# A change to a kernel

A Trainium2 kernel in raw Bass. Each change is traced through the code before it is run; then its result is given, and at the end why.

## The inputs

From the reference program:

~~~python
kernel_name = 'mk_decoder_postln_d2_seqx_r4_aec3b8'
~~~

The reference program's inputs, by name, type and shape:

~~~text
x: float32 [32, 128, 256]
ctx_1024: float32 [32, 128, 256]
mask_BxS2_bk0: bool [32, 128]
L0_attn_a_param: float32 [256]
L0_attn_w_in: float32 [8, 32, 32]
L0_attn_b_in: float32 [8, 32]
L0_attn_w_a: float32 [8, 32, 32]
L0_attn_b_a: float32 [8, 32]
L0_xattn_Wq: float32 [256, 256]
L0_xattn_Wk: float32 [256, 256]
L0_xattn_Wv: float32 [256, 256]
L0_ffn_wg: float32 [256, 8]
L0_ffn_w1: float32 [8, 256, 1024]
L0_ffn_b1: float32 [8, 1024]
L0_ffn_w2: float32 [8, 1024, 256]
L0_ffn_b2: float32 [8, 256]
L1_attn_wq: float32 [256, 2, 128]
L1_attn_wk: float32 [256, 2, 128]
L1_attn_wv: float32 [256, 2, 128]
L1_attn_wo: float32 [2, 128, 256]
L1_xattn_Wq: float32 [256, 256]
L1_xattn_bq: float32 [256]
L1_xattn_Wk: float32 [256, 256]
L1_xattn_bk: float32 [256]
L1_xattn_Wv: float32 [256, 256]
L1_xattn_bv: float32 [256]
L1_xattn_Wo: float32 [256, 256]
L1_xattn_bo: float32 [256]
L1_ffn_hasher_w: float32 [32, 256]
L1_ffn_keys: float32 [64, 32]
L1_ffn_values_down: float32 [64, 256, 32]
L1_ffn_values_up: float32 [64, 32, 256]
L1_ffn_scale: float32 [1]
~~~

## The kernel

This version passes the check below. Parts that the changes do not touch are left out, as marked.

~~~python
from contextlib import ExitStack
import numpy as np
import concourse.bass as bass
from concourse import mybir
F32 = mybir.dt.float32
BF16 = mybir.dt.bfloat16
F32R = mybir.dt.float32r
I32 = mybir.dt.int32
U8 = mybir.dt.uint8
ALU = mybir.AluOpType
ACT = mybir.ActivationFunctionType
AX = mybir.AxisListType.X
P = 128
B, S, D = 32, 128, 256
NC_ = D // P
UB = 2
T = UB * S
UNITS = B // UB
# ... lines 19 to 29 left out
def constants():
    f = np.float32
    pos = np.arange(S, dtype=f)
    half = D // 2
# ... lines 34 to 51 left out
    def row(a):
# ... lines 53 to 73 left out
    at, parts, where = 0, [], {}
# ... lines 75 to 81 left out
        self.nc, self.start, self.tile, self.size, self.at = nc, start, tile, size, 0
    def reset(self, at=0):
        self.at = at
    def take(self, shape, rounded=None):
        n = int(np.prod(shape[1:]))
        if rounded:
            self.at = -(-self.at // 8) * 8
        assert self.at + n <= self.size, (self.at + n, self.size)
        self.at += n
        if rounded:
            return self.view(rounded, self.at - n, shape)
        return self.shaped(self.tile[:, self.at - n:self.at], shape)
# ... lines 94 to 107 left out
        self.fixed = isinstance(i, int)
# ... lines 109 to 116 left out
    def back(self, k):
        return Unit(self.i, self.c - k, self.m)
    def at(self, k, count):
        u = self.back(k)
        return u if not u.fixed or 0 <= u.n < count else None
def pipelined(eng, count, lag, step, unroll=2, peel=0, first=0, tail=None):
# ... lines 123 to 131 left out
def done(eng, sem, u, per=1):
    if u.fixed and u.n < 0:
        return
    eng.wait_ge(sem, (u.n + 1) * per)
def landed(eng, sems, u, per=1):
    if u.fixed and u.n < 0:
        return
    eng.wait_ge(sems[u.p], (u.div(2) + 1) * (16 * per))
# ... lines 140 to 143 left out
def decoder(nc, a, where, out):
    ctx = ExitStack()
    with ctx:
        def sb(name, shape, dt=F32):
            return ctx.enter_context(nc.sbuf_tensor(name, shape, dt))
# ... lines 149 to 154 left out
        psum = ctx.enter_context(nc.psum_tensor("psum", [P, 8, 512], F32))
        def bank(k):
            return psum[:, k, :]
# ... lines 158 to 176 left out
        ident = table("ident")
# ... lines 178 to 181 left out
        w.update({n: sb(n, [P, NC_, D]) for n in ("L1_xattn_Wq", "L1_xattn_Wo")})
        w_route = sb("w_route", [P, NC_, E0])
        w_hash = sb("w_hash", [P, NC_, PD])
        w_keys = sb("w_keys", [PD, NE1])
        VEC_ROWS = 10 + E0 * HID0 // P
        vec_rows = sb("vec_rows", [VEC_ROWS, P])
        vec = sb("vec", [P, VEC_ROWS])
        V_A, V_BIN, V_BQ, V_BK, V_B1 = 0, 2, 6, 8, 10
        hgate_b = sb("hgate_b", [P, 4])
        sp_tmp = sb("sp_tmp", [P, 3, NC_])
        ndecay = sb("ndecay", [P, NC_])
        pdecay = sb("pdecay", [P, NC_])
        kb_par = sb("kb_par", [P, 2, NC_])
        bv2_b = sb("bv2_b", [P, UB * D])
        bo_b = sb("bo_b", [P, D])
        b2_b = arena_w.take([P, E0, D])
        scale_b = sb("scale_b", [P, 1])
        ARENA_X, ARENA_Y = 23040, 14464
        arena_x = Arena(nc, -(-nc.sbuf_base // 32) * 32, sb("arena_x", [P, ARENA_X]), ARENA_X)
        arena_y = Arena(nc, -(-nc.sbuf_base // 32) * 32, sb("arena_y", [P, ARENA_Y]), ARENA_Y)
        mask_in = sb("mask_in", [B, S], U8)
        mask_f = sb("mask_f", [B, S])
        mask_key = sb("mask_key", [P, B])
        mask_one = sb("mask_one", [P, P], BF16)
        ident_bf = sb("ident_bf", [P, P], BF16)
        causal_bf = sb("causal_bf", [P, P], BF16)
        wait_cell = sb("wait_cell", [1, 2])
        minus_half = sb("minus_half", [P, UB, 1])
        logits = sb("logits", [P, B, E0])
        gates = sb("gates", [P, TOP0, B])
        slot_g = sb("slot_g", [P, TOP0, B], I32)
        slot_row = sb("slot_row", [P, SLOTS // P], I32)
# ... lines 214 to 221 left out
        at = 0
# ... lines 223 to 229 left out
        for g, name in enumerate(("L0_attn_w_in", "L0_attn_w_a")):
            for h in range(D // BW):
                c, r = divmod(h, P // BW)
# ... lines 233 to 236 left out
        loads.append((mask_in[:, :], a["mask"]))
# ... lines 238 to 242 left out
        for name in ("L1_xattn_Wq", "L1_xattn_Wk", "L1_xattn_Wv", "L1_xattn_Wo"):
# ... lines 244 to 301 left out
        def setup_scalar(act):
# ... lines 303 to 306 left out
            nc.scalar.activation(sp_tmp[:, 0, :], vec[:, V_A:V_A + 2], ACT.Abs).then_inc(s_act_setup, 1)
# ... lines 308 to 310 left out
            nc.scalar.activation(sp_tmp[:, 2, :], sp_tmp[:, 1, :], ACT.Ln, bias=1.0).then_inc(s_act_setup, 1)
        def setup_tensor(pe):
            pe.wait_ge(s_const, 16 * N_EARLY)
            nc.tensor.transpose(bank(7)[:, 0:VEC_ROWS], vec_rows[:, :],
                                ident[0:VEC_ROWS, 0:VEC_ROWS]).then_inc(s_vecT, 1)
            pe.wait_ge(s_maskf, 1)
            nc.tensor.transpose(bank(6)[:, 0:B], mask_f[:, :], ident[0:B, 0:B]).then_inc(s_maskT, 1)
        def setup_vector(dve):
# ... lines 319 to 321 left out
            nc.vector.tensor_copy(vec[:, :], bank(7)[:, 0:VEC_ROWS]).then_inc(s_vec, 1)
            dve.wait_ge(s_vec, 1)
            nc.vector.tensor_scalar(hgate_b[:, :], vec[:, V_BIN:V_BIN + 4], 0.5, None, ALU.mult).then_inc(s_setup, 1)
# ... lines 325 to 335 left out
            nc.vector.memset(mask_one[:, :], -BIG).then_inc(s_setup, 1)
            nc.vector.tensor_copy(ident_bf[:, :], ident).then_inc(s_setup, 1)
# ... lines 338 to 376 left out
        def rstd(pool, u, stats, sems):
            s_st, s_ag, s_rs, s_out = sems
            done(pool, s_ag, u)
            nc.gpsimd.tensor_tensor(stats[:, :, 8:9], stats[:, :, 9:10], minus_half[:, :, :], ALU.pow).then_inc(s_rs, 1)
        def to_feature(dst, src):
            for c in range(NC_):
                for b in range(UB):
                    ins = nc.tensor.transpose(dst[:, c * T + b * S:c * T + (b + 1) * S],
                                              src[:, b, c * P:(c + 1) * P], ident)
            return ins
        def project_features(dst, name, src):
            for m in range(NC_):
                for c in range(NC_):
                    ins = nc.tensor.matmul(dst[:, m * T:(m + 1) * T], w[name][:, c, m * P:(m + 1) * P],
                                           src[:, c, :], start=(c == 0), stop=(c == NC_ - 1))
            return ins
        def project_rows(dst, name, src):
            for b in range(UB):
                for c in range(NC_):
                    ins = nc.tensor.matmul(dst[:, b * D:(b + 1) * D], src[:, c, b * S:(b + 1) * S],
                                           w[name][:, c, :], start=(c == 0), stop=(c == NC_ - 1))
            return ins
        def chunks(ap):
            return ap.rearrange("p (c t) -> p c t", c=NC_)
# ... lines 401 to 408 left out
        def matmul_split(dst, left, right, start, stop):
            for k, (a_, b_) in enumerate(((0, 0), (0, 1), (1, 0))):
                ins = nc.tensor.matmul(dst, left[a_], right[b_], start=start and k == 0, stop=stop and k == 2,
                                       skip_group_check=True)
# ... lines 413 to 440 left out
        a_qp, a_qr, a_kt, a_kr, a_sc, a_r2 = (sem("a_" + n) for n in ("qp", "qr", "kt", "kr", "sc", "r2"))
# ... lines 442 to 473 left out
        def a_tensor(pe):
# ... lines 475 to 483 left out
            def step(t):
# ... lines 485 to 515 left out
                if u4:
# ... lines 517 to 520 left out
                    project(bank(5), "L0_xattn_Wk", A["cF"][:, u4.p], par=True).then_inc(a_k, 1)
# ... lines 522 to 525 left out
                        ins = nc.tensor.matmul(bank(6)[:, b * D:(b + 1) * D], A["sc"][:, u5.p, b, :],
                                               A["v"][:, u5.p, b, :], start=True, stop=True)
                    ins.then_inc(a_ret, 1)
                if u4:
                    done(pe, a_x1F, u4)
                    done(pe, a_qp, u4.back(1), 2)
                    project(bank(4), "L0_xattn_Wq", A["x1F"][:, u4.p], par=True).then_inc(a_q, 1)
                if u6:
                    done(pe, a_x2, u6)
                    done(pe, a_x2F, u6.back(1))
                    to_feature(bank(0), A["x2"][:, u6.p]).then_inc(aT_x2, 1)
                if u3:
                    done(pe, a_x1, u3)
                    to_feature(bank(1), A["x1"][:, u3.p]).then_inc(aT_x1, 1)
# ... lines 540 to 557 left out
                if u3:
# ... lines 559 to 561 left out
                    to_feature(bank(3), A["cx"][:, u3.p]).then_inc(aT_c, 1)
                if u0:
                    landed(pe, a_in, u0)
                    done(pe, a_thx, u0.back(1))
                    to_feature(bank(2), A["x"][:, u0.p]).then_inc(aT_x, 1)
# ... lines 567 to 572 left out
        def a_scalar(act):
            act.wait_ge(s_setup, N_DECAY)
            act.wait_ge(a_init, 2)
            def step(t):
# ... lines 577 to 584 left out
                if u1:
                    done(act, a_gate, u1)
                    for c in range(NC_):
                        ins = nc.scalar.activation(A["tha"][:, u1.p, c, :], bank(3)[:, c * T:(c + 1) * T], ACT.Tanh,
                                                   bias=hgate_b[:, 2 + c:3 + c], scale=0.5)
                    ins.then_inc(a_tha, 1)
                    done(act, a_g1, u1.back(2))
                    for c in range(NC_):
                        ins = nc.scalar.activation(A["thx"][:, u1.p, c, :], bank(2)[:, c * T:(c + 1) * T], ACT.Tanh,
                                                   bias=hgate_b[:, c:c + 1], scale=0.5)
# ... lines 595 to 598 left out
                    for c in range(NC_):
                        ins = nc.scalar.activation(A["a"][:, u1.p, c, :], A["tha"][:, u1.p, c, :], ACT.Exp,
                                                   bias=ndecay[:, c:c + 1], scale=ndecay[:, c:c + 1])
                    ins.then_inc(a_dec, 1)
                    done(act, a_u, u1.back(2))
                    for c in range(NC_):
                        ins = nc.scalar.activation(seq(A["inv"][:, u1.p, c, :])[:, :, 1:S],
                                                   seq(A["tha"][:, u1.p, c, :])[:, :, 0:S - 1], ACT.Exp,
                                                   bias=pdecay[:, c:c + 1], scale=pdecay[:, c:c + 1])
                    ins.then_inc(a_inv, 1)
                if u6:
                    done(act, aT_x2, u6)
                    done(act, a_logit, u6.back(2))
                    nc.scalar.activation(A["x2F"][:, u6.p], chunks(bank(0)), ACT.Copy).then_inc(a_x2F, 1)
                if u3:
                    done(act, aT_x1, u3)
                    done(act, a_q, u3.back(2))
                    nc.scalar.activation(A["x1F"][:, u3.p], chunks(bank(1)), ACT.Copy).then_inc(a_x1F, 1)
                if u6:
                    done(act, a_logit, u6)
                    nc.scalar.activation(logits[:, bass.ds(u6.n * UB, UB), :],
                                         bank(7)[:, 256:256 + UB * E0].rearrange("p (b e) -> p b e", e=E0),
                                         ACT.Copy).then_inc(a_lg, 1)
# ... lines 622 to 671 left out
                    nc.vector.tensor_tensor(A["sc"][:, u5.p], bank(7)[:, 0:UB * S].rearrange("p (b s) -> p b s", b=UB),
                                            bc("decay_t", UB), ALU.mult).then_inc(a_sc, 1)
# ... lines 674 to 854 left out
            nc.tensor.matmul(bank(0), table("before"), oh, start=True, stop=True)
# ... lines 856 to 891 left out
            def step(u):
                done(act, kv_p, u)
                landed4(act, kv_st, u.back(4))
                nc.scalar.activation(KV["kv"][:, u.c % 4, 0], bank(2 + 2 * u.p), ACT.Copy).then_inc(kv_s, 1)
                nc.scalar.activation(KV["kv"][:, u.c % 4, 1], bank(3 + 2 * u.p), ACT.Copy).then_inc(kv_s, 1)
# ... lines 897 to 903 left out
            def step(t):
                u0, u2 = t.at(0, KV_FIRST), t.at(2, KV_FIRST)
                if u0 and u0.n >= 4:
                    kv_load(sp, u0)
                if u2:
                    done(sp, kv_s, u2, 2)
                    sp.dma_start(kv_d[u2.n], KV["kv"][:, u2.c % 4]).then_inc(kv_st[u2.c % 4], 16)
# ... lines 911 to 963 left out
            def step(t):
                v = t.back(-2)
                if t.c % 2 == 0 and not (t.fixed and not 2 <= t.n < TILES - 2):
                    done(sp, m_yp, t.back(1))
                    m_weights(sp, v)
                u = t.at(2, TILES)
                if u:
                    done(sp, m_y, u, 2)
                    sp.dma_start(y_t[u.n], M["y"][:, u.p]).then_inc(m_st[u.p], 16)
# ... lines 973 to 1014 left out
        def m_scalar(act):
            def step(t):
                u = t.at(1, TILES)
                if u:
                    if u.c % 2 == 0:
                        act.wait_ge(m_b1, u.div(2) + 1)
                    for m in range(HC):
# ... lines 1022 to 1026 left out
                        nc.scalar.activation(M["hr"][:, m % 4, :], bank(2 + m % 4), ACT.Relu,
                                             bias=b1_e[:, (u.c // 2) % 2, m:m + 1]).then_inc(m_hs, 1)
                        if m == 0:
                            done(act, m_yp, u.back(1))
                        nc.scalar.activation(M["h"][:, 0, m, :], bank(2 + m % 4), ACT.Relu,
                                             bias=b1_e[:, (u.c // 2) % 2, m:m + 1]).then_inc(m_hh, 1)
                u0 = t.at(0, TILES)
                if u0:
                    done(act, m_T, u0)
                    done(act, m_hp, u0.back(2), HC)
                    for c in range(NC_):
                        nc.scalar.activation(M["xF"][:, u0.p, 0, c, :], bank(c), ACT.Copy).then_inc(m_xh, 1)
# ... lines 1039 to 1124 left out
        c_qt, c_qr, c_kt, c_kr, c_mx, c_sub, c_sum, c_p, c_r4 = (
            sem("c_" + n) for n in ("qt", "qr", "kt", "kr", "mx", "sub", "sum", "p", "r4"))
# ... lines 1127 to 1140 left out
        def kv_rest_tensor(pe):
            for k in range(KV_REST):
# ... lines 1143 to 1145 left out
                project_rows(bank(5 + 2 * (k % 2)), "L1_xattn_Wv", KV["cF_rest"][:, k]).then_inc(kr_p, 1)
            pe.wait_ge(kr_s, 2 * KV_REST)
        def kv_rest_scalar(act):
            for k in range(KV_REST):
                act.wait_ge(kr_p, k + 1)
                landed4(act, kr_st, Unit(0, k - 4, 4))
                for j in range(2):
                    nc.scalar.activation(KV["kv_rest"][:, k % 4, j], bank(4 + 2 * (k % 2) + j),
                                         ACT.Copy).then_inc(kr_s, 1)
                act.wait_ge(kr_s, 2 * (k + 1))
                act.dma_start(kv_d[KV_FIRST + k], KV["kv_rest"][:, k % 4]).then_inc(kr_st[k % 4], 16)
        def c_sync(sp):
            def step(t):
                if t.fixed and t.n < 2:
                    for k in ((0, 1), range(2, KV_REST))[t.n]:
                        kv_rest_load(sp, k)
                u = t.at(0, UNITS)
                if u:
                    done(sp, c_mix, u.back(2), 2)
                    sp.dma_start(C["x2"][:, u.p], x2_u[u.n]).then_inc(c_in[u.p], 16)
                u = t.at(5, UNITS)
                if u:
                    done(sp, c_x4, u)
                    sp.dma_start(x4_u[u.n], C["x4"][:, u.p]).then_inc(c_st[u.p], 16)
                if t.fixed and t.n == 0:
                    sp.dma_start(X["mask_u8"], a["mask"].rearrange("(a b) s -> a (b s)", a=1)
                                 .broadcast_to([P, B * S])).then_inc(x_mask_in, 16)
                if t.fixed and t.n == UNITS:
                    for k in range(4):
                        sp.wait_ge(kr_st[k], 16 * ((KV_REST + 3 - k) // 4))
                    for k in range(E_EARLY):
                        e_load(sp, Unit(0, k, 4))
# ... lines 1178 to 1190 left out
        def ln_result(act, u, src, dst, stats, sems):
            done(act, sems[2], u, 2)
            for b in range(UB):
                ins = nc.scalar.activation(dst[:, b, :], src[:, b, :], ACT.Identity, scale=stats[:, b, 8:9],
                                           bias=stats[:, b, 11:12])
# ... lines 1196 to 1225 left out
        def c_tensor(pe):
# ... lines 1227 to 1235 left out
            def step(t):
                u1, u2, u3 = (t.at(k, UNITS) for k in (2, 3, 4))
                if u1:
                    done(pe, c_x3, u1)
                    done(pe, c_x3F, u1.back(1))
                    to_feature(bank(0), C["x3"][:, u1.c % 4]).then_inc(c_x3T, 1)
# ... lines 1242 to 1250 left out
                if u2:
# ... lines 1252 to 1256 left out
                    nc.tensor.matmul(bank(4), ident_bf[:, :],
                                     causal_bf[:, None, :].broadcast_to([P, UB * H1, S]), start=True, stop=False,
                                     skip_group_check=True)
# ... lines 1260 to 1295 left out
        def c_scalar(act):
            kv_rest_scalar(act)
            def step(t):
                u0, u1, u2, u3, u4 = (t.at(k, UNITS) for k in (1, 2, 3, 4, 5))
                if u1:
                    done(act, c_x3T, u1)
                    done(act, c_v, u1.back(1))
                    nc.scalar.activation(C["x3F"], chunks(bank(0)), ACT.Copy).then_inc(c_x3F, 1)
                if u3:
                    done(act, c_pT, u3)
                    done(act, c_o, u3.back(1))
                    nc.scalar.activation(C["pT"], heads(bank(5)), ACT.Copy).then_inc(c_pTs, 1)
# ... lines 1308 to 1310 left out
                if u1:
                    done(act, c_q, u1)
                    done(act, c_S, u1.back(2))
                    nc.scalar.activation(C["q"][64:P, u1.p], bank(1)[64:P, :].rearrange("p (h t) -> p h t", h=H1),
                                         ACT.Copy).then_inc(c_q2, 1)
                if u3:
                    done(act, c_o, u3)
                    done(act, c_wo, u3.back(1))
                    nc.scalar.activation(C["oF"], chunks(bank(6)), ACT.Copy).then_inc(c_os, 1)
# ... lines 1320 to 1328 left out
                if u1:
                    done(act, c_k, u1)
                    done(act, c_S, u1.back(1))
                    nc.scalar.activation(C["k"][64:P], bank(2)[64:P, :].rearrange("p (h t) -> p h t", h=H1),
                                         ACT.Copy).then_inc(c_k2, 1)
# ... lines 1334 to 1342 left out
                if u1:
                    done(act, c_v, u1)
                    done(act, c_o, u1.back(2))
                    nc.scalar.activation(C["v"][:, u1.p], seqs(bank(3)), ACT.Copy).then_inc(c_vs, 1)
            pipelined(act, UNITS, C_LAG, step, unroll=4)
        def c_vector(dve):
# ... lines 1349 to 1362 left out
            def step(t):
# ... lines 1364 to 1372 left out
                if u0:
                    landed(dve, c_in, u0)
                    landed(dve, c_y, u0, 4)
# ... lines 1376 to 1388 left out
                if u2:
                    done(dve, c_S, u2)
                    nc.vector.tensor_reduce(C["mx"], heads(bank(4)), AX, ALU.max, negate=True).then_inc(c_mx, 1)
                    done(dve, c_mx, u2)
                    done(dve, c_ex, u2.back(1))
                    nc.vector.tensor_scalar(C["less"], C["mx"], 1.0 / P, None, ALU.mult).then_inc(c_sub, 1)
# ... lines 1395 to 1402 left out
                    nc.vector.reciprocal(C["rec"], C["sum"][:, u2.p]).then_inc(c_sum, 1)
            pipelined(dve, UNITS, C_LAG, step, unroll=4)
        add("sync", c_sync)
        add("gpsimd", c_gpsimd)
        add("tensor", c_tensor)
        add("scalar", c_scalar)
        add("vector", c_vector)
        arena_x.reset()
        VW = 2 * HD
        X = {}
        X["x4"] = arena_x.take([P, 2, UB, D])
# ... lines 1414 to 1420 stand in the diff
        X["mx"] = arena_x.take([P, 2, P])
        X["mT"] = arena_x.take([P, 2, P], "x_less_max")
        X["pick"] = arena_x.take([P, 4, P], "x_pick")
        X["xb"] = arena_x.take([P, 4, UB, D])
        X["v"] = arena_x.take([P, 2, UB, NH, VW])
        X["eT"] = arena_x.take([P, 2, NH * S])
        X["aF"] = arena_x.take([P, NC_, T])
        X["x5"] = arena_x.take([P, 2, UB, D])
        X["r"] = arena_x.take([P, UB, D])
        X["rec"] = arena_x.take([P, NC_, S])
        X["half"] = arena_x.take([P, 2, VW])
        x_mask_in, x_mask, x_mkey = sem("x_mask_in"), sem("x_mask"), sem("x_mkey")
        X_st = sb("X_st", [P, UB, 10])
        x_in, x_st = sem2("x_in"), sem2("x_st")
        x_xT, x_q, x_S, x_mxT, x_less, x_pv, x_wo = (
            sem("x_" + n) for n in ("xT", "q", "S", "mxT", "less", "pv", "wo"))
        x_xF, x_qs, x_ks, x_ex, x_mT = (
            sem("x_" + n) for n in ("xF", "qs", "ks", "ex", "mT"))
        x_vs, x_mx, x_rec, x_at, x_r, x_xb, x_one = (
            sem("x_" + n) for n in ("vs", "mx", "rec", "at", "r", "xb", "one"))
        ln5 = [sem("ln5_" + n) for n in ("st", "ag", "rs", "out")]
        x_x5 = ln5[3]
        E_LAG, E_TAIL = 4, 2
        def seq_done(eng, s, u, b, per=1, k=None):
            if u.fixed and u.n < 0:
                return
            if b < 0:
                u, b = u.back(1), b + 2
                if u.fixed and u.n < 0:
                    return
            eng.wait_ge(s, u.n * (2 * per) + (b * per + (per if k is None else k)))
        E_EARLY = 2
        def e_load(sp, u):
            done(sp, x_xb, u.back(2))
            done(sp, x_xT, u.back(2))
            landed(sp, c_st, u)
            sp.dma_start(X["x4"][:, u.p], x4_u[u.n]).then_inc(x_in[u.p], 16)
            done(sp, x_ks, u.back(2), 4)
            done(sp, x_vs, u.back(2))
            sp.dma_start(X["kv"][:, u.p], kv_d[u.n]).then_inc(x_in[u.p], 16)
# ... lines 1461 to 1463 left out
        def e_sync(sp):
            def step(t):
                u = t.at(0, UNITS)
                if u and not (u.fixed and u.n < E_EARLY):
                    e_load(sp, u)
                if t.fixed and t.n == 1:
                    for k in range(2):
                        sp.wait_ge(c_st[k], 16 * per_parity)
                    d_weights(sp)
                u = t.at(4, UNITS)
                if u:
                    e_store(sp, u)
                if t.fixed and t.n == UNITS - 1:
                    d_load(sp, Unit(0, 0, 4))
                    d_load(sp, Unit(0, 1, 4))
            pipelined(sp, UNITS, E_LAG, step, unroll=4, peel=4, tail=E_TAIL)
            e_store(sp, Unit(0, UNITS - 2, 4))
            for part, per in ((x_ks, 4), (x_vs, 1), (x_q, 1), (x_mask, 1), (x_xb, 1)):
                sp.wait_ge(part, UNITS * per)
# ... lines 1483 to 1491 stand in the diff
                    done(pool, x_r, u.back(4))
                    for b in range(UB):
                        ins = nc.gpsimd.tensor_tensor(X["xb"][:, u.c % 4, b, :], X["x4"][:, u.p, b, :], bo_b[:, :],
                                                      ALU.add)
# ... lines 1496 to 1502 stand in the diff
                                          X["mask_u8"][:, bass.ds(u.n * T, T)]).then_inc(x_mask, 1)
                    seq_done(pool, x_ex, u.back(2), 1, 2)
                    done(pool, x_mask, u)
# ... lines 1506 to 1511 stand in the diff
            project_rows(bank(6), "L1_xattn_Wo", X["aF"]).then_inc(x_wo, 1)
        D0, D1 = Unit(0, 0, 4), Unit(0, 1, 4)
        def e_tensor(pe):
# ... lines 1515 to 1555 stand in the diff
                for c in range(NC_):
                    for par in range(2):
                        for kind in range(2):
                            for quad in range(4):
                                at = (4 * quad + 2 * c + par) * S
                                left = (X["v"][:, u.p, b, 8 * c + 2 * quad + par, :], X["half"][:, par, :])[kind]
                                ins = nc.tensor.matmul(
                                    bank(7)[32 * quad:32 * quad + 32, (kind * NC_ + c) * S:(kind * NC_ + c + 1) * S],
# ... lines 1564 to 1571 stand in the diff
                if u1:
# ... lines 1573 to 1628 stand in the diff
                seq_done(act, x_less, u, b, 2, half + 1)
                seq_done(act, x_pv, u.back(1), b)
                nc.scalar.activation(X["eT"][:, b, half * 1024:(half + 1) * 1024].rearrange("p (q n) -> p q n", q=2),
                                     psum[:, 4:6, :], ACT.Exp, scale=HD ** -0.5,
                                     bias=X["mask_key"][:, u.p, b:b + 1]).then_inc(x_ex, 1)
# ... lines 1634 to 1650 stand in the diff
                    d_take_turned(act, D1, 0)
                    d_exp(act, D0)
                    d_high_x5(act, D0)
                    d_take_hash(act, D1, 1)
                    d_take_weights(act, D0)
                    d_take_similar(act, D1)
                if u0:
                    landed(act, x_in, u0, 2)
                    seq_done(act, x_less, u0.back(2), 1, 2)
                    for par, name in enumerate(("even_heads", "odd_heads")):
                        for c in range(NC_):
                            nc.scalar.activation(X["k"][:, u0.p, par, c * T:(c + 1) * T],
# ... lines 1663 to 1686 stand in the diff
            done(dve, x_xb, u)
            done(dve, x_x5, u.back(1))
            nc.vector.tensor_tensor(X["r"], seqs(bank(6)), X["xb"][:, u.c % 4], ALU.add).then_inc(x_r, 1)
            done(dve, x_r, u)
            ln_stats(dve, u, X["r"], X_st, ln5)
        def e_result(dve, u):
            landed(dve, x_st, u.back(2))
            ln_apply(dve, u, X["r"], X["x5"][:, u.p], X_st, ln5)
        def e_vector(dve):
            nc.vector.memset(X["v"].rearrange("p a b h o -> p (a b h o)"), 0.0).then_inc(x_one, 1)
            nc.vector.memset(X["half"].rearrange("p a o -> p (a o)"), 0.0).then_inc(x_one, 1)
            dve.wait_ge(x_one, 2)
            for par in range(2):
                nc.vector.memset(X["half"][:, par, par * HD:(par + 1) * HD], 1.0).then_inc(x_one, 1)
# ... lines 1701 to 1711 stand in the diff
                seq_done(dve, x_at, u, b - 1)
                nc.vector.reciprocal(X["rec"], bank(7)[:, D:2 * D].rearrange("p (c s) -> p c s", c=NC_))\
                    .then_inc(x_rec, 1)
                seq_done(dve, x_rec, u, b)
                nc.vector.tensor_tensor(X["aF"][:, :, b * S:(b + 1) * S],
                                        bank(7)[:, 0:D].rearrange("p (c s) -> p c s", c=NC_), X["rec"],
                                        ALU.mult).then_inc(x_at, 1)
# ... lines 1719 to 1735 stand in the diff
                    choose(dve, D0, 2)
                if u2:
                    normalise(u2, 1)
                if u2 and not u1:
                    d_low_x5(dve, D0)
                if u0:
                    landed(dve, x_in, u0, 2)
                    seq_done(dve, x_pv, u0.back(2), 1)
                    for par in range(2):
                        ins = nc.vector.tensor_tensor(
                            X["v"][:, u0.p].rearrange("p b (i k) o -> p (b i) k o", k=2)[:, :, par,
                                                                                       par * HD:(par + 1) * HD],
                            X["kv"][:, u0.p, 1].rearrange("p (i k d) -> p i k d", k=2, d=HD)[:, :, par, :],
                            bv2_b[:, :].rearrange("p (i k d) -> p i k d", k=2, d=HD)[:, :, par, :], ALU.add)
                    ins.then_inc(x_vs, 1)
# ... lines 1751 to 1802 left out
        wT_d = nc.dram_tensor("wT_d", [UNITS, NE1, T], F32, kind="Internal").ap()
# ... lines 1804 to 1810 left out
        d_va, d_vb, d_vs = (sem("d_" + n) for n in ("va", "vb", "vs"))
# ... lines 1812 to 1837 left out
        def d_spread(sp, u, before):
# ... lines 1839 to 1843 left out
            rows = wT_d[u.n].rearrange("(j q) t -> q j t", q=4)
            for half in range(2):
                if before:
                    slice_done(sp, d_g, before, 4 * half + 3)
                for q in range(4):
                    sp.dma_start(K["w"][32 * q:32 * q + 32, half],
                                 rows[q, None, half * WH:(half + 1) * WH, :].broadcast_to([32, WH, T])
                                 ).then_inc(d_wl[half], 16)
        def d_sync(sp):
            def step(t):
                u0, u1, u2, u3 = (t.at(k, UNITS) for k in range(4))
                if u0:
                    d_load(sp, u0)
                if t.fixed and t.n == 2:
                    e_store(sp, Unit(0, UNITS - 1, 4))
                if u3:
                    done(sp, d_out, u3)
                    sp.dma_start(out_u[u3.n], K["x5"][:, u3.c % 4]).then_inc(d_st[u3.p], 16)
                if u1:
                    d_spread(sp, u1, u2)
# ... lines 1864 to 1867 left out
            def step(t):
                u2, u3 = t.at(2, UNITS), t.at(3, UNITS)
                for s in range(SL):
                    if u2:
                        slice_done(pool, d_gh, u2, s)
                        slice_done(pool, d_up, u2, s - 4)
                        nc.gpsimd.tensor_tensor(K["gP"][:, s % 4, 1], K["g"][:, s % 2],
                                                K["gP"][:, s % 4, 0].bitcast(F32), ALU.subtract).then_inc(d_gl, 1)
                    if s == 1 and t.fixed and t.n == 2:
                        rstd(pool, Unit(0, UNITS - 1, 4), X_st, ln5)
                    if s == 3 and u3:
                        rstd(pool, u3, K_st, ln6)
            pipelined(pool, UNITS, D_LAG, step, unroll=4, first=2)
        def d_turn(pe, u, k):
            landed(pe, d_in, u)
            done(pe, d_xF, u.back(1))
            to_feature(bank(k), K["x5"][:, u.c % 4]).then_inc(d_xT, 1)
        def d_hash(pe, u, k):
            done(pe, d_xF, u)
            if u.fixed and u.n == 1:
                done(pe, d_sims, u.back(1))
            else:
                done(pe, d_wT, u.back(1))
            for c in range(NC_):
                ins = nc.tensor.matmul(bank(k)[0:PD, 0:T], w_hash[:, c, :], K["x5F"][:, u.p, c, :],
                                       start=(c == 0), stop=(c == NC_ - 1))
            ins.then_inc(d_h, 1)
        def d_similar(pe, u):
            done(pe, d_hF, u)
            done(pe, d_sims, u.back(1))
            done(pe, d_wT, u.back(1))
            for b in range(UB):
                ins = nc.tensor.matmul(bank(1)[:, T + b * NE1:T + (b + 1) * NE1],
                                       K["hF"][:, b * S:(b + 1) * S], w_keys[:, :], start=True, stop=True)
            ins.then_inc(d_sim, 1)
        def d_weights_turn(pe, u):
# ... lines 1904 to 1906 left out
            nc.tensor.transpose(bank(1)[:, T + S:T + 2 * S], K["ex"].rearrange("p b e -> p (b e)"),
                                ident).then_inc(d_wTp, 1)
        def d_tensor(pe):
# ... lines 1910 to 1912 left out
            def up(u, s):
                slice_done(pe, d_gl, u, s)
                if u.fixed and u.n == 0 and s == 0:
                    pe.wait_ge(x_r, UNITS)
# ... lines 1917 to 1960 left out
        def d_take_turned(act, u, k):
            done(act, d_xT, u)
            done(act, d_h, u.back(2))
            done(act, d_xl, u.back(2))
            nc.scalar.activation(K["x5F"][:, u.p], chunks(bank(k)), ACT.Copy).then_inc(d_xF, 1)
        def d_take_hash(act, u, k):
            done(act, d_h, u)
            done(act, d_sim, u.back(1))
            nc.scalar.activation(K["hF"], bank(k)[0:PD, 0:T], ACT.Copy).then_inc(d_hF, 1)
        def d_take_similar(act, u):
            done(act, d_sim, u)
            done(act, d_top, u.back(1), N_TOP)
            nc.scalar.activation(K["sim"], bank(1)[:, T:T + UB * NE1].rearrange("p (b e) -> p b e", b=UB),
                                 ACT.Copy).then_inc(d_sims, 1)
# ... lines 1975 to 1977 left out
        def d_high_x5(act, u):
            done(act, d_xF, u)
            slice_done(act, d_z, u.back(2), SL - 1)
            nc.scalar.activation(K["x5P"][:, u.p, 0], K["x5F"][:, u.p], ACT.Copy).then_inc(d_xh, 1)
        def d_take_weights(act, u):
            done(act, d_wTp, u)
            done(act, d_wst, u.back(1), 32)
            nc.scalar.activation(K["wT"], bank(1)[:, T + S:T + 2 * S], ACT.Copy).then_inc(d_wT, 1)
        def d_scalar(act):
            def high(u, s):
                slice_done(act, d_g, u, s)
                slice_done(act, d_up, u, s - 4)
                nc.scalar.activation(K["gP"][:, s % 4, 0], K["g"][:, s % 2], ACT.Copy).then_inc(d_gh, 1)
# ... lines 1991 to 2130 left out
~~~

## The check

Each version is built for the chip and then run in the instruction-level simulator with its race detector on. The run must end, and the outputs must be finite and agree with the reference within bounds. A version can fail by a data race, a semaphore race, a deadlock, NaN or inf, wrong values, a read of memory that it has not written, or a refusal by the build. The simulator fills memory that was never written with NaN and refuses most reads of bytes that still belong to an earlier tile. The race detector takes semaphore waits and drains, with what follows from them, as order. Queue order serves between TensorE's matmuls and transposes, except in the row-tile case below; on another engine it does not order a compute instruction's write after an earlier compute instruction's read, whatever the distance. It also counts as data races, when nothing orders them, two engines on one PSUM bank and 32-partition quadrant, reads included; two matmuls from different row tiles of one tiling mode into one bank and quadrant; and two Pool instructions in which different Q7 cores both read or both write the same 16 partitions, the cores being counted from each operand's start partition. A wait on an engine's compute instruction covers its earlier compute instructions. Most reads of SBUF or PSUM bytes last written under another tensor's name are refused, padding included.

## Change 1, to the kernel above

~~~diff
--- before.py
+++ after.py
@@ -1414,7 +1414,7 @@
         X["kv"] = arena_x.take([P, 2, 2, NC_ * T])
         X["x4F"] = arena_x.take([P, NC_, T])
         X["mask_u8"] = arena_x.take([P, B * S // 4]).bitcast(U8)
-        X["q"] = arena_x.take([P, 2, NC_, T])
+        X["q"] = arena_x.take([P, 4, NC_, T])
         X["k"] = arena_x.take([P, 2, 2, NC_ * T])
         X["mask"] = arena_x.take([P, T]).bitcast(BF16).rearrange("p (u t) -> p u t", u=2)
         X["mask_key"] = arena_x.take([P, 2, UB])
@@ -1483,9 +1483,6 @@
             d_spread(sp, Unit(0, 0, 4), None)
         def e_gpsimd(pool):
             def step(t):
-                u = t.at(3, UNITS)
-                if u:
-                    rstd(pool, u, X_st, ln5)
                 u = t.at(0, UNITS)
                 if u:
                     landed(pool, x_in, u, 2)
@@ -1496,7 +1493,7 @@
                     ins.then_inc(x_xb, 1)
                     if t.fixed and t.n == 0:
                         pool.wait_ge(x_mask_in, 16)
-                    seq_done(pool, x_S, u.back(2), 1)
+                    seq_done(pool, x_S, u.back(2), 1, 2)
                     done(pool, x_mkey, u.back(1))
                     carry(pool, 4)
                     nc.gpsimd.tensor_copy(X["mask"][:, u.p, :],
@@ -1506,6 +1503,9 @@
                     carry(pool, 5)
                     nc.gpsimd.tensor_copy(X["mask_key"][:, u.p, :],
                                           mask_key[:, bass.ds(u.n * UB, UB)]).then_inc(x_mkey, 1)
+                u = t.at(3, UNITS)
+                if u:
+                    rstd(pool, u, X_st, ln5)
             pipelined(pool, UNITS, E_LAG, step, unroll=4, peel=4, tail=E_TAIL)
         def e_output(pe, u):
             seq_done(pe, x_at, u, 1)
@@ -1515,41 +1515,52 @@
             for part in (c_os, c_ex, c_pTs):
                 pe.wait_ge(part, UNITS)
             pe.wait_ge(x_one, 6)
-            def scores(u, b):
-                seq_done(pe, x_mT, u, b - 1)
-                for quad in range(4):
-                    row = slice(32 * quad, 32 * quad + 1)
-                    nc.tensor.matmul(bank(quad), mask_one[row, :],
-                                     X["mask"][row, u.p, None, b * S:(b + 1) * S].broadcast_to([1, 4, S]),
-                                     start=True, stop=False, skip_group_check=True)
+            def scores_and_less(sc, less):
+                if less:
+                    v, vb, half = less
+                    seq_done(pe, x_mT, v, vb)
+                    seq_done(pe, x_ex, v, vb, 2, 1) if half else seq_done(pe, x_ex, v, vb - 1, 2)
+                    less_quads = (2 * half, 2 * half + 1)
+                if sc:
+                    u, b, part = sc
+                    seq_done(pe, x_mx, u, b - 1, 2, part + 1)
+                    if part:
+                        seq_done(pe, x_mT, u, b - 1)
+                    for quad in (2 * part, 2 * part + 1):
+                        row = slice(32 * quad, 32 * quad + 1)
+                        nc.tensor.matmul(bank(quad), mask_one[row, :],
+                                         X["mask"][row, u.p, None, b * S:(b + 1) * S].broadcast_to([1, 4, S]),
+                                         start=True, stop=False, skip_group_check=True)
+                if less:
+                    for j in range(4):
+                        for quad in less_quads:
+                            rows = slice(32 * quad, 32 * quad + 32)
+                            nc.tensor.matmul(bank(4 + quad % 2)[:, j * S:(j + 1) * S], X["pick"][rows, j, :],
+                                             X["mT"][rows, vb, :], start=(j == 0), stop=False, skip_group_check=True)
                 for c in range(NC_):
-                    for quad in range(4):
-                        rows = slice(32 * quad, 32 * quad + 32)
-                        ins = nc.tensor.matmul(bank(quad)[:, c * 2 * S:(c + 1) * 2 * S],
-                                               X["q"][rows, u.p, c, b * S:(b + 1) * S],
-                                               X["k"][rows, u.p, :, c * T + b * S:c * T + (b + 1) * S],
-                                               start=False, stop=(c == 1), skip_group_check=True)
-                ins.then_inc(x_S, 1)
+                    if sc:
+                        for quad in (2 * part, 2 * part + 1):
+                            rows = slice(32 * quad, 32 * quad + 32)
+                            got = nc.tensor.matmul(bank(quad)[:, c * 2 * S:(c + 1) * 2 * S],
+                                                   X["q"][rows, u.c % 4, c, b * S:(b + 1) * S],
+                                                   X["k"][rows, u.p, :, c * T + b * S:c * T + (b + 1) * S],
+                                                   start=False, stop=(c == 1), skip_group_check=True)
+                    if less:
+                        for par in range(2):
+                            j = 2 * c + par
+                            for quad in less_quads:
+                                rows = slice(32 * quad, 32 * quad + 32)
+                                ins = nc.tensor.matmul(bank(4 + quad % 2)[:, j * S:(j + 1) * S],
+                                                       X["k"][rows, v.p, par, c * T + vb * S:c * T + (vb + 1) * S],
+                                                       X["q"][rows, v.c % 4, c, vb * S:(vb + 1) * S],
+                                                       start=False, stop=(j == 3), skip_group_check=True)
+                if sc:
+                    got.then_inc(x_S, 1)
+                if less:
+                    ins.then_inc(x_less, 1)
             def turn_max(u, b):
-                seq_done(pe, x_mx, u, b)
-                nc.tensor.transpose(bank(0)[:, 0:P], X["mx"][:, b, :], ident).then_inc(x_mxT, 1)
-            def keys_first(u, b, half):
-                seq_done(pe, x_mT, u, b)
-                seq_done(pe, x_ex, u, b, 2, 1) if half else seq_done(pe, x_ex, u, b - 1, 2)
-                for j in range(4):
-                    for quad in (2 * half, 2 * half + 1):
-                        rows = slice(32 * quad, 32 * quad + 32)
-                        nc.tensor.matmul(bank(4 + quad % 2)[:, j * S:(j + 1) * S], X["pick"][rows, j, :],
-                                         X["mT"][rows, b, :], start=(j == 0), stop=False, skip_group_check=True)
-                for j in range(4):
-                    c, par = divmod(j, 2)
-                    for quad in (2 * half, 2 * half + 1):
-                        rows = slice(32 * quad, 32 * quad + 32)
-                        ins = nc.tensor.matmul(bank(4 + quad % 2)[:, j * S:(j + 1) * S],
-                                               X["k"][rows, u.p, par, c * T + b * S:c * T + (b + 1) * S],
-                                               X["q"][rows, u.p, c, b * S:(b + 1) * S],
-                                               start=False, stop=(j == 3), skip_group_check=True)
-                ins.then_inc(x_less, 1)
+                seq_done(pe, x_mx, u, b, 2)
+                nc.tensor.transpose(bank(3)[:, 0:P], X["mx"][:, b, :], ident).then_inc(x_mxT, 1)
             def values(u, b):
                 seq_done(pe, x_ex, u, b, 2)
                 seq_done(pe, x_at, u, b - 1)
@@ -1564,8 +1575,13 @@
                                     left, X["eT"][:, b, at:at + S],
                                     start=(c == par == kind == 0), stop=(c == par == kind == 1), skip_group_check=True)
                 ins.then_inc(x_pv, 1)
-            def step(t):
-                u0, u1, u2, u3 = (t.at(k, UNITS) for k in range(4))
+            def turn_input(u):
+                landed(pe, x_in, u, 2)
+                to_feature(bank(6), X["x4"][:, u.p]).then_inc(x_xT, 1)
+            def step(t):
+                un, u0, u1, u2, u3 = (t.at(k, UNITS) for k in range(-1, 4))
+                if t.fixed and t.n == 0:
+                    turn_input(u0)
                 if t.fixed and t.n == 1:
                     for part in (c_x3F, c_qr, c_kr, c_q2, c_k2, c_vs, c_r4):
                         pe.wait_ge(part, UNITS)
@@ -1573,56 +1589,52 @@
                     done(pe, x_qs, u1)
                     done(pe, x_ks, u1, 4)
                     done(pe, x_mask, u1)
-                    scores(u1, 0)
+                scores_and_less(u1 and (u1, 0, 0), u2 and (u2, 0, 1))
+                if u0:
+                    done(pe, x_xF, u0)
+                    project_features(bank(6), "L1_xattn_Wq", X["x4F"]).then_inc(x_q, 1)
+                elif u1:
+                    done(pe, x_r, u3.back(1))
+                    done(pe, x_qs, u1)
+                    d_turn(pe, D0, 6)
+                scores_and_less(u1 and (u1, 0, 1), u2 and (u2, 1, 0))
+                if u2 and not u1:
+                    seq_done(pe, x_mx, u2, 1, 2)
+                    d_similar(pe, D0)
+                if u2:
+                    done(pe, x_vs, u2)
+                    values(u2, 0)
+                if u1 and not u0:
+                    d_hash(pe, D0, 6)
+                if u1:
+                    turn_max(u1, 0)
+                else:
+                    if u2:
+                        seq_done(pe, x_mT, u2, 1)
+                        d_turn(pe, D1, 0)
+                scores_and_less(u1 and (u1, 1, 0), u2 and (u2, 1, 1))
+                if u2 and not u1:
+                    d_hash(pe, D1, 1)
                 if u3:
-                    if u1:
-                        done(pe, x_qs, u1)
+                    if u0:
+                        done(pe, x_qs, u0)
                     else:
                         done(pe, d_hF, D0)
+                        done(pe, x_r, u3.back(1))
                     e_output(pe, u3)
-                if u2:
-                    keys_first(u2, 1, 0)
-                    if not u1:
-                        seq_done(pe, x_mx, u2, 1)
-                        d_similar(pe, D0)
-                    done(pe, x_vs, u2)
-                    values(u2, 0)
-                if u1:
-                    turn_max(u1, 0)
-                if u2 and not u1:
-                    seq_done(pe, x_mT, u2, 1)
-                    d_turn(pe, D1, 0)
-                if u2:
-                    keys_first(u2, 1, 1)
-                if u2 and not u1:
-                    d_hash(pe, D1, 1)
-                if u1:
-                    scores(u1, 1)
-                if u0:
-                    landed(pe, x_in, u0, 2)
-                    done(pe, x_r, u0.back(3))
-                    done(pe, x_qs, u0.back(1))
-                    to_feature(bank(6), X["x4"][:, u0.p]).then_inc(x_xT, 1)
-                if u1 and not u0:
-                    done(pe, x_r, u3)
-                    done(pe, x_qs, u1)
-                    d_turn(pe, D0, 6)
-                if u1:
-                    keys_first(u1, 0, 0)
+                scores_and_less(u1 and (u1, 1, 1), u1 and (u1, 0, 0))
                 if u2:
                     values(u2, 1)
                 if u2 and not u1:
                     d_weights_turn(pe, D0)
                     d_similar(pe, D1)
+                if un:
+                    done(pe, x_qs, u0)
+                    if u3:
+                        done(pe, x_r, u3)
+                    turn_input(un)
                 if u1:
                     turn_max(u1, 1)
-                if u0:
-                    done(pe, x_xF, u0)
-                    project_features(bank(6), "L1_xattn_Wq", X["x4F"]).then_inc(x_q, 1)
-                if u1 and not u0:
-                    d_hash(pe, D0, 6)
-                if u1:
-                    keys_first(u1, 0, 1)
             pipelined(pe, UNITS, E_LAG, step, unroll=4, peel=4, tail=E_TAIL)
         def e_scalar(act):
             def exps(u, b, half):
@@ -1634,17 +1646,33 @@
             def less_rows(u, b):
                 seq_done(act, x_mxT, u, b)
                 seq_done(act, x_less, u.back(1), b, 2)
-                nc.scalar.activation(X["mT"][:, b, :], bank(0)[:, 0:P], ACT.Copy).then_inc(x_mT, 1)
-            def step(t):
-                u0, u1, u2 = t.at(0, UNITS), t.at(1, UNITS), t.at(2, UNITS)
-                if u1:
-                    done(act, x_mkey, u1)
+                nc.scalar.activation(X["mT"][:, b, :], bank(3)[:, 0:P], ACT.Copy).then_inc(x_mT, 1)
+            def take_turned(u):
+                done(act, x_xT, u)
+                done(act, x_q, u.back(1))
+                nc.scalar.activation(X["x4F"], chunks(bank(6)), ACT.Copy).then_inc(x_xF, 1)
+            def step(t):
+                un, u0, u1, u2 = (t.at(k, UNITS) for k in range(-1, 3))
+                if t.fixed and t.n == 0:
+                    take_turned(u0)
+                if u2:
+                    exps(u2, 0, 1)
+                if u0:
+                    done(act, x_q, u0)
+                    for c in range(NC_):
+                        ins = nc.scalar.activation(X["q"][:, u0.c % 4, c, :], bank(6)[:, c * T:(c + 1) * T],
+                                                   ACT.Identity, bias=vec[:, V_BQ + c:V_BQ + c + 1])
+                    ins.then_inc(x_qs, 1)
+                elif u1:
+                    d_take_turned(act, D0, 6)
                 if u2:
                     exps(u2, 1, 0)
-                if u1:
-                    less_rows(u1, 0)
                 if u2 and not u1:
                     d_take_similar(act, D0)
+                if u1 and not u0:
+                    d_take_hash(act, D0, 6)
+                if u1:
+                    less_rows(u1, 0)
                 if u2:
                     exps(u2, 1, 1)
                 if u2 and not u1:
@@ -1663,24 +1691,13 @@
                                                  X["kv"][:, u0.p, 0, c * T:(c + 1) * T], ACT.Identity,
                                                  bias=kb_par[:, par, c:c + 1],
                                                  scale=table(name)).then_inc(x_ks, 1)
-                    done(act, x_xT, u0)
-                    done(act, x_q, u0.back(1))
-                    nc.scalar.activation(X["x4F"], chunks(bank(6)), ACT.Copy).then_inc(x_xF, 1)
-                if u1 and not u0:
-                    d_take_turned(act, D0, 6)
-                if u1:
+                if u1:
+                    done(act, x_mkey, u1)
                     exps(u1, 0, 0)
+                if un:
+                    take_turned(un)
+                if u1:
                     less_rows(u1, 1)
-                if u1 and not u0:
-                    d_take_hash(act, D0, 6)
-                if u0:
-                    done(act, x_q, u0)
-                    for c in range(NC_):
-                        ins = nc.scalar.activation(X["q"][:, u0.p, c, :], bank(6)[:, c * T:(c + 1) * T], ACT.Identity,
-                                                   bias=vec[:, V_BQ + c:V_BQ + c + 1])
-                    ins.then_inc(x_qs, 1)
-                if u1:
-                    exps(u1, 0, 1)
             pipelined(act, UNITS, E_LAG, step, unroll=4, peel=4, tail=E_TAIL)
         def e_residual(dve, u):
             done(dve, x_wo, u)
@@ -1701,11 +1718,12 @@
             nc.vector.memset(X["mx"].rearrange("p b o -> p (b o)"), 0.0).then_inc(x_one, 1)
             nc.vector.tensor_copy(X["pick"], table("pick")[:, :, None].broadcast_to([P, 4, P])).then_inc(x_one, 1)
             dve.wait_ge(x_one, 6)
-            def less_max(u, b):
-                seq_done(dve, x_S, u, b)
+            def less_max(u, b, part):
+                seq_done(dve, x_S, u, b, 2, part + 1)
                 seq_done(dve, x_mxT, u.back(1), b)
-                nc.vector.tensor_reduce(X["mx"][:, b, :].rearrange("p (q j) -> p q j", q=4)[:, :, 0:4],
-                                        psum[:, 0:4, :].rearrange("p q (k s) -> p q k s", s=S), AX, ALU.max,
+                quads_ = slice(2 * part, 2 * part + 2)
+                nc.vector.tensor_reduce(X["mx"][:, b, :].rearrange("p (q j) -> p q j", q=4)[:, quads_, 0:4],
+                                        psum[:, quads_, :].rearrange("p q (k s) -> p q k s", s=S), AX, ALU.max,
                                         negate=True).then_inc(x_mx, 1)
             def normalise(u, b):
                 seq_done(dve, x_pv, u, b)
@@ -1719,17 +1737,20 @@
             def step(t):
                 u0, u1, u2, u3 = (t.at(k, UNITS) for k in range(4))
                 if u1:
-                    less_max(u1, 0)
-                if u3:
-                    e_residual(dve, u3)
+                    less_max(u1, 0, 0)
+                    less_max(u1, 0, 1)
                 if u2 and not u1:
                     choose(dve, D0, 0)
                 if u2:
                     normalise(u2, 0)
                 if u1:
-                    less_max(u1, 1)
+                    less_max(u1, 1, 0)
                 if u2 and not u1:
                     choose(dve, D0, 1)
+                if u3:
+                    e_residual(dve, u3)
+                if u1:
+                    less_max(u1, 1, 1)
                 if u3:
                     e_result(dve, u3)
                 if u2 and not u1:
~~~

### Trace

1. The diff, hunk by hunk.
   - `X["q"]` goes from 2 to 4 slots.
   - Pool: `rstd` moves to the end of its step, and the `x_S` wait becomes per 2.
   - `scores` and `keys_first` merge into `scores_and_less`. Banks 0-3 are scored in two parts, banks 4 and 5 take the less halves, and `x_S` counts 2 per sequence.
   - `turn_max` moves from bank 0 to bank 3. The new `turn_input` looks one unit ahead (`un`) through bank 6.
   - PE step reordered: `e_output(u3)` now sits after the third `scores_and_less`.
   - ACT: `mT` is read from bank 3, `take_turned(un)` is new, `q` is indexed by `u.c % 4`, and the order changes.
   - DVE: `less_max` is split in parts, and `e_residual(u3)` moves behind `normalise(u2, 0)` and `less_max(u1, 1, 0)`.

2. Space. `q` adds 2·2·256 = 1024 words. The printed X takes sum to about 20.6K words of 23040 (with NH = 16 and VW = 32, as the indices imply), and `take` asserts this. `mask_u8` lies before `q`, so the early load into it does not move. This fits.

3. Does `un` run past unit 15 in a looped step, where `at` returns a unit without a range test? `pipelined` is left out. However, `e_sync` uses the same count, lag, unroll, peel and tail, and issues `d_load` under `t.fixed and t.n == UNITS - 1`. Step 15 must therefore be fixed, so `un` is None there. At step 14, `un` is 15. `back(-2)` is already used in the M phase. No hang arises here.

4. Semaphore counts. `seq_done(..., x_S, u, b, 2, part + 1)` waits for 4n + 2b + part + 1. PE emits (0,0), (0,1), (1,0), (1,1) in each step, so unit 1, b=1, part 0 is the 7th increment: 4 + 2 + 1 = 7. `x_mx` goes the same way on DVE. `x_less` comes in the order (u2,0,1), (u2,1,0), (u2,1,1), (u1,0,0), with (u1,0,1) in the next step, so it is monotone. Pool's `x_S` wait is 4(n+1) for unit u-2, which covers every reader of that mask slot.

5. Banks 0-3. Scores part p waits for the `x_mx` of the preceding sequence's part p, so the DVE reads are over. Bank 3 also takes the transpose. `turn_max` waits `x_mx(u, b, 2)`, and the next part 1 waits `x_mT(u, b-1)` before it writes bank 3. Each score bank has a single row tile. Banks 4 and 5 hold quads 0 and 1, then 2 and 3, with `x_ex` waits between the halves. These orders hold.

6. Slots of `q` and `k`. ACT writes `q[t % 4]` at step t. The last read of unit t-4 is less (t-4, 1, 1) at step t-2, and ACT waited for its `x_less` in `exps(u2, 1, 1)` then. `k[u0.p]` is written after `seq_done(act, x_less, u0.back(2), 1, 2)`; the wait also covers PE's earlier score reads. Both close.

7. Bank 6. At step t, project q follows `x_xF(u0)`, `e_output(u3)` follows `x_qs(u0)`, and `turn_input(un)` follows `x_qs(u0)` and `x_r(u3)`. At step 16, `d_turn(D0, 6)` waits `x_r` of unit 12 (13), the last bank user at step 15. Then `d_hash` waits `d_xF`, and `e_output(13)` waits `d_hF` and `x_r`. Bank 6 is ordered.

8. Can the new order deadlock? At step 4, PE's `x_xF(4)` came from ACT's `take_turned(un)` in step 3. That copy needs `x_xT(4)`, issued by PE before `turn_max(u1, 1)`. The issue waits `x_r(0)` from DVE's `e_residual(0)`, which needs `x_wo(0)`, earlier on PE, and the completed `less_max(u1, 1, 0)` on DVE, whose `x_S` is also earlier on PE. Pool's late `rstd(u3)` waits on `x_ex(u2, 1)`, which does not depend on `e_result(u3)`. At step 17, `d_turn(D1, 0)` precedes `d_hash(D1, 1)`, and ACT consumes them in that order. No cycle appears in the printed waits.

9. `X["aF"]` is `arena_x.take([P, NC_, T])`, a single buffer. Its writer is `normalise`: `X["aF"][:, :, b * S:(b + 1) * S]`. Its reader is `e_output`: `project_rows(bank(6), "L1_xattn_Wo", X["aF"])`. Does moving both `e_output` and `e_residual` keep them apart? Take step 3, with u3 = 0 and u2 = 1.
   - DVE now runs `less_max(2,0,0)`, `less_max(2,0,1)`, `normalise(1, 0)`, `less_max(2,1,0)`, `e_residual(0)`.
   - PE now runs `values(1, 0)`, `turn_max(2, 0)`, `scores_and_less((2,1,0),(1,1,1))`, `e_output(0)`.
   - `normalise(1, 0)` waits `x_pv` of (1, 0), its own `x_at` and `x_rec`. It then writes columns 0:128 of `aF` with unit 1's rows.
   - `e_output(0)` waits `x_at` of (0, 1), that is 2, already met since step 2. It reads `aF` columns 0:128, expecting unit 0.

10. Does another wait order the pair? Before the change, `e_residual(u3)`, with its `done(dve, x_wo, u)`, preceded `normalise(u2, 0)`, so the DVE write came after the matmul reads. That wait now stands after the write. `x_pv(1, 0)` is incremented by PE before `e_output(0)`, so it covers no read of that output. In the other direction, the PE waits between `values(1, 0)` and `e_output(0)` are `x_mx(2,0)`, `x_mT(1,1)`, `x_ex(1,1)` and `x_qs(3)`. The `x_mx(2,0)` increments precede `normalise(1, 0)` on DVE. `x_mT(1,1)` is from the previous step. `x_ex(1,1)` and `x_qs(3)` come from ACT, with no link to that multiply. PE's wait on `x_at(1, 0)` stands only in `values(1, 1)`, after `e_output(0)`. Nothing orders DVE's write and PE's read in either direction.

11. Forecast. The `aF` conflict occurs from step 3 onward on every schedule: it is an unordered SBUF write and read on two engines. Values may also be wrong, since unit 1's block can replace unit 0's before its projection, but the race detector meets the pair first. The other new accesses are closed by their waits.

Verdict before the run: it fails with a data race (chance of passing: 3 in 100).

### Result

The version failed with a data race.

~~~text
RaceCondition: Single-core race (core 0)
WRITE(arena_x) without proper synchronization with prior op READ(arena_x) which is PE instruction #4220, but this WRITE is only synchronized with PE instructions through #4196.
Prior Instruction I-8346 :  PE Matmult wait:S[x_at]>=2 out=[dt.float32@psum_set+3072:[[4096, 128], [1, 256]]] in=[dt.float32@L1_xattn_Wo_set:[[512, 128], [1, 256]], dt.float32@arena_x_set+18184:[[23040, 128], [1, 128]]] start_tensor_calc=True stop_tensor_calc=False tile_size=(128, 128) tile_position=(0, 0) 
Current Instruction I-16723 : DVE TensorTensor wait:S[x_rec]>=3 out=[dt.float32@arena_x_set+18184:[[23040, 128], [256, 2], [1, 128]]] in=[dt.float32@psum_set+3584:[[4096, 128], [1, 256]], dt.float32@arena_x_set+20232:[[23040, 128], [1, 256]]] op=AluOpType.mult  update:S[x_at]++1
~~~

## Trying a fix

Steps 9 and 10 found this. The DVE write waiting x_rec>=3 is normalise(1, 0), at arena_x+18184, the start of X["aF"]; PE #4220, waiting x_at>=2, is e_output(0) reading it. DVE's waits reach only PE #4196. The write needs x_wo of the older unit; a wait moves no tensor.

~~~diff
--- before.py
+++ after.py
@@ -1743,4 +1743,6 @@
                     choose(dve, D0, 0)
                 if u2:
+                    if u3:
+                        done(dve, x_wo, u3)
                     normalise(u2, 0)
                 if u1:
~~~

The x_wo increment of e_output(u3) follows all its reads of X["aF"], so both normalise calls on u2 now write after them. On PE nothing before e_output(u3) needs x_at of u2: values(u2, 1) stands later, and x_at(u3, 1) is from the preceding step. No cycle shows, also at steps 16 and 17 with the d_hF wait. No space or count changes. The remaining risk is a hidden fault in the D phase, whose arena layout is left out. Chance of passing: 85 in 100.

The patched version passed the check.

The run confirms that the `x_wo` wait orders the write after the read; the patched version was not run on a chip. The patch cures the fault. It gives up the overlap of `normalise(u2, 0)` with `e_output(u3)`, and `less_max(u1, 1, 0)` now stands behind that wait. Two slots of `X["aF"]` by `u.p` would keep both, for 512 more words.

## Why change 1 failed

The check takes semaphore waits as order between engines, and the Trainium skill's architecture overview calls unsynchronized concurrent access by independent engines a real hazard. Before the change, the `x_wo` wait in `e_residual(u3)` stood ahead of `normalise(u2, 0)`, so one slot of `X["aF"]` was enough. On a chip, unit 1's rows could replace unit 0's before projection; how often was not run.

The trace in hindsight. The forecast was right; steps 9 and 10 decided it.

Step 7 holds as well: in "waits `x_r` of unit 12 (13)" the bracket is the semaphore value, 12 + 1. At step 16 `u3` is 13, so `u3.back(1)` is 12, and `e_output(12)` was the last bank 6 user at step 15. Unit 13 projects only later in step 16.

Recounted and holding: the 7th `x_S` increment, 4(n+1), and a printed space sum of about 20.55K words. Step 3 inferred the fixed last step from `e_sync`, because `pipelined` is left out. The patched version keeps the changed order of calls on every engine and adds one wait on DVE, so its pass settles the deadlock and bank 6 doubts for that version, in the simulator only.

To carry over. When a reordering moves a consumer and the wait on its completion behind the producer's next write, check whether the buffer between them has a slot for each unit in flight, or whether another wait still orders that write after the read; a wait that now stands after the write does not protect that write.
